# A change to a kernel

A Trainium2 kernel in raw Bass. Each change is traced through the code before it is run; then its result is given, and at the end why.

## The inputs

From the reference program:

~~~python
kernel_name = 'mk_conv_attn_hybrid_d2_conv_nhwc256_76ab5a'
~~~

The reference program's inputs, by name, type and shape:

~~~text
x: float32 [2, 64, 64, 256]
L0_conv_W_lk: float32 [256, 256]
L0_conv_W_rk: float32 [256, 256]
L0_conv_W_lv: float32 [256, 256]
L0_conv_W_rv: float32 [256, 256]
L0_conv_W_out: float32 [256, 256]
L0_conv_ln_agg_g: float32 [256]
L0_conv_ln_agg_b: float32 [256]
L0_conv_W1: float32 [256, 512]
L0_conv_b1: float32 [512]
L0_conv_W2: float32 [512, 256]
L0_conv_b2: float32 [256]
L0_conv_ln2_g: float32 [256]
L0_conv_ln2_b: float32 [256]
L1_attn_Wq: float32 [256, 256]
L1_attn_bq: float32 [256]
L1_attn_Wk: float32 [256, 256]
L1_attn_bk: float32 [256]
L1_attn_Wv: float32 [256, 256]
L1_attn_bv: float32 [256]
L1_ffn_U_i: float32 [256, 256]
L1_ffn_V_i: float32 [256, 256]
L1_ffn_b_i: float32 [256]
L1_ffn_U_f: float32 [256, 256]
L1_ffn_V_f: float32 [256, 256]
L1_ffn_b_f: float32 [256]
L1_ffn_U_c: float32 [256, 256]
L1_ffn_V_c: float32 [256, 256]
L1_ffn_b_c: float32 [256]
L1_ffn_U_o: float32 [256, 256]
L1_ffn_V_o: float32 [256, 256]
L1_ffn_b_o: float32 [256]
~~~

## The kernel

This version passes the check below. Parts that the changes do not touch are left out, as marked.

~~~python
from contextlib import ExitStack
import numpy as np
import concourse.bass as bass
# ... lines 4 to 9 stand in the diff
P = 128
B, N, D = 2, 64, 256
H = 8
DK = D // H
G = 2
HG = H // G
T = N * N
KT = D // P
LN_EPS = 1e-5
class Phase:
    def __init__(self, nc, stack, name):
        self.nc, self.stack, self.name, self.sems = nc, stack, name, []
        stack.callback(self.clear)
    def clear(self):
        with self.nc.Block() as block:
            @block.sync
            def _(sp):
                for sem in self.sems:
                    sp.sem_clear(sem)
    def sb(self, name, shape, dtype=F32):
        return self.stack.enter_context(self.nc.sbuf_tensor(f"{self.name}_{name}", shape, dtype))
    def ps(self, name, shape):
        return self.stack.enter_context(self.nc.psum_tensor(f"{self.name}_{name}", shape, F32))
    def sem(self, name):
# ... lines 34 to 45 stand in the diff
    with ExitStack() as stack:
        ph = Phase(nc, stack, f"sc{b}")
        ident = ph.sb("ident", [P, P])
        wlk = ph.sb("wlk", [P, KT, D])
        wrk = ph.sb("wrk", [P, KT, D])
        lkT = ph.sb("lkT", [P, G, T])
        rkT = ph.sb("rkT", [P, G, T])
        BLK = 512
        NBLK = T // BLK
        with ExitStack() as inner:
# ... lines 56 to 58 left out
            psT = pj.ps("psT", [P, KT, BLK])
            psP = pj.ps("psP", [P, 2 * G, BLK])
            w_in = pj.sem("w_in")
            x_in = [pj.sem(f"x_in{s}") for s in range(2)]
            turned = pj.sem("turned")
# ... lines 64 to 66 left out
            start_at_head(nc, [turned, xT_done, projected, stored])
            with nc.Block() as block:
                @block.sync
                def _(sp):
                    sp.dma_start(ident[:, :], ident_d).then_inc(w_in, 16)
                    sp.dma_start(wlk[:, :, :], k_rows(w_lk)).then_inc(w_in, 16)
                    sp.dma_start(wrk[:, :, :], k_rows(w_rk)).then_inc(w_in, 16)
                    xb = x[b].rearrange("x a d -> (x a) d")
                    with sp.Fori(0, NBLK // 2) as i:
                        for s in range(2):
                            n = i * 2 + s
                            sp.wait_ge(turned, HEAD + n - 1)
                            sp.dma_start(xin[:, s], xb[bass.ds(n * BLK, BLK), :].rearrange("(t p) d -> p t d", p=P)).then_inc(x_in[s], 16)
                @block.tensor
                def _(pe):
                    pe.wait_ge(w_in, 48)
                    with pe.Fori(0, NBLK // 2) as i:
                        for s in range(2):
# ... lines 85 to 87 left out
                            for k in range(KT):
                                for t in range(BLK // P):
                                    mm = pe.transpose(psT[:, k, t * P:(t + 1) * P], xin[:, s, t, k * P:(k + 1) * P], ident[:, :])
                            mm.then_inc(turned, 1)
                            pe.wait_ge(xT_done, HEAD + n + 1)
                            for j in range(2 * G):
                                w, g = (wlk, wrk)[j // G], j % G
                                pe.wait_ge(stored, HEAD + (n - 1) * (2 * G) + j + 1)
                                for k in range(KT):
                                    mm = pe.matmul(psP[:, j, :], w[:, k, g * P:(g + 1) * P], xT[:, s, k, :], start=(k == 0), stop=(k == KT - 1))
                                mm.then_inc(projected, 1)
                @block.scalar
                def _(act):
                    with act.Fori(0, NBLK // 2) as i:
                        for s in range(2):
                            n = i * 2 + s
                            act.wait_ge(turned, HEAD + n + 1)
                            act.wait_ge(projected, HEAD + (n - 1) * (2 * G))
                            nc.scalar.copy(xT[:, s], psT[:, :, :]).then_inc(xT_done, 1)
                @block.vector
                def _(dve):
                    with dve.Fori(0, NBLK // 2) as i:
                        for s in range(2):
                            n = i * 2 + s
                            for j in range(2 * G):
                                dst = (lkT, rkT)[j // G]
                                dve.wait_ge(projected, HEAD + n * (2 * G) + j + 1)
                                nc.vector.tensor_copy(dst[:, j % G, bass.ds(n * BLK, BLK)], psP[:, j, :]).then_inc(stored, 1)
        with ExitStack() as inner:
# ... lines 117 to 134 left out
            shifted = sm.sem("shifted")
# ... lines 136 to 145 left out
            with nc.Block() as block:
                @block.gpsimd
                def _(pool):
                    with pool.Fori(0, NA // 2) as i:
                        for s in range(2):
                            n = i * 2 + s
                            pool.wait_ge(scored, HEAD + n - 1)
                            for g in range(G):
                                nc.gpsimd.tensor_copy(lks[:, s, g], lk_v[:, g, bass.ds(n * AB, AB), :]).then_inc(lk_cut, 1)
                @block.tensor
                def _(pe):
                    with pe.Fori(0, NA // 2) as i:
                        for s in range(2):
# ... lines 159 to 162 left out
                            for a in range(AB):
                                for g in range(G):
                                    for h in range(HG):
                                        r = slice(h * DK, (h + 1) * DK)
                                        mm = pe.matmul(psS[g * N:(g + 1) * N, s, h, a * N:(a + 1) * N], lks[r, s, g, a, :], rks[r, s, g, a, :],
                                                       start=True, stop=True, tile_position=(h * DK, g * N))
                            mm.then_inc(scored, 1)
# ... lines 170 to 221 left out
def mix_phase(nc, b, x, w_lv, w_rv, ident_d, sel_d, mask_d, att, o_d):
    with ExitStack() as stack:
        ph = Phase(nc, stack, f"mx{b}")
        ident = ph.sb("ident", [P, P])
# ... lines 226 to 231 left out
        with ExitStack() as inner:
            rp = Phase(nc, inner, f"rp{b}")
            psT = rp.ps("psT", [P, 2, 512])
            psR = rp.ps("psR", [P, 2, 512])
            w_in = rp.sem("w_in")
            x_in = [rp.sem(f"x_in{s}") for s in range(2)]
            turned = rp.sem("turned")
# ... lines 239 to 256 left out
                    def turn(n, s, i):
                        pe.wait_ge(x_in[s], i * 32 + 32)
                        pe.wait_ge(xT_done, HEAD + n - 1)
                        for k in range(KT):
                            mm = pe.transpose(psT[:, s, k * P:(k + 1) * P], xin[:, s, k * P:(k + 1) * P], ident[:, :])
                        mm.then_inc(turned, 1)
# ... lines 263 to 293 left out
        with ExitStack() as inner:
            mp = Phase(nc, inner, f"mp{b}")
            YB = 8
            NYB = N // YB
            ZS = 4
# ... lines 299 to 303 left out
            Z = mp.sb("Z", [P, ZS, YB, D])
            cut = mp.sb("cut", [P, 2, 4, D])
            oS = mp.sb("oS", [P, 2, D])
            psT = mp.ps("psT", [P, 512])
# ... lines 308 to 313 left out
            zeroed = mp.sem("zeroed")
            psO_clear = mp.sem("psO_clear")
            turned = mp.sem("turned")
# ... lines 317 to 336 left out
                    def load(n, s):
                        sp.wait_ge(turned, HEAD + n - 1)
                        sp.dma_start(xin[:, s, :], x[b, bass.ds(n * 2, 2)].rearrange("x a d -> (x a) d")).then_inc(x_in[s], 16)
                        sp.wait_ge(gathered, HEAD + (n - 1) * NQ)
                        for c in range(2):
                            sp.dma_start(pair[c * N:(c + 1) * N, s, c], att[b, bass.ds(n * 2 + c, 1)].rearrange("o a (h y) -> (o a) h y", y=N)).then_inc(a_in[s], 16)
# ... lines 343 to 356 left out
                    def turn(n, s, r):
                        pe.wait_ge(x_in[s], r * 16 + 16)
                        pe.wait_ge(xT_done, HEAD + n)
                        for k in range(KT):
                            mm = pe.transpose(psT[:, k * P:(k + 1) * P], xin[:, s, k * P:(k + 1) * P], ident[:, :])
                        mm.then_inc(turned, 1)
# ... lines 363 to 388 left out
                    def step(n, s, r, first=False, last=False):
                        for c in range(NQ):
                            if c == 0:
                                pe.wait_ge(a_in[s], r * 32 + 32)
                            mix(n, s, c)
                            if c > 0:
                                gather(n, c - 1)
                            elif not first:
                                gather(n - 1, NQ - 1)
                            if c == 1 and not last:
                                turn(n + 1, 1 - s, r + s)
                            if c == 2 and not last:
                                lv(n + 1, 1 - s)
                        if last:
                            gather(n, NQ - 1)
# ... lines 404 to 436 left out
                    def step(n, s, r, first=False, last=False):
                        cut_heads(n, 0)
                        if not first:
                            keep_o(n - 1, 1 - s, r)
                        cut_heads(n, 1)
                        if not last:
                            keep_xT(n + 1, 1 - s)
                        cut_heads(n, 2)
                        if not last:
                            keep_lv(n + 1, 1 - s)
                        cut_heads(n, 3)
# ... lines 448 to 488 left out
        ph = Phase(nc, stack, "de")
        ident = ph.sb("ident", [P, P])
# ... lines 491 to 498 left out
        hT = ph.sb("hT", [P, 2, KT, P])
# ... lines 500 to 518 left out
        w_in = ph.sem("w_in")
# ... lines 520 to 569 left out
                def turn(dst, src, blocks, done):
                    for k in range(blocks):
                        mm = pe.transpose(dst[:, k * P:(k + 1) * P], src[:, k * P:(k + 1) * P], ident[:, :])
                    mm.then_inc(done, 1)
                def product(dst, lhsT, w, blocks, done):
                    for k in range(blocks):
                        mm = pe.matmul(dst, lhsT[:, k, :], w[:, k, :], start=(k == 0), stop=(k == blocks - 1))
                    mm.then_inc(done, 1)
# ... lines 578 to 701 left out
def attention_phase(nc, b, t_d, xlT_d, wqT, bq, wkT, bk, wvT, bv, ident_d, t2_d):
    NT = T // P
    BLK = 512
    NBLK = T // BLK
    KB = BLK // P
    with ExitStack() as stack:
        ph = Phase(nc, stack, f"at{b}")
        ident = ph.sb("ident", [P, P])
# ... lines 710 to 720 left out
            w_in = pj.sem("w_in")
# ... lines 722 to 778 left out
        with ExitStack() as inner:
# ... lines 780 to 782 left out
            S = ap.sb("S", [P, 2, NBLK, BLK])
# ... lines 784 to 790 left out
            tin = ap.sb("tin", [P, 2, D])
            t2 = ap.sb("t2", [P, 2, D])
            psS = ap.ps("psS", [P, 4, BLK])
            psT = ap.ps("psT", [P, 2, BLK])
# ... lines 795 to 802 left out
            shifted = ap.sem("shifted")
            exped = ap.sem("exped")
            turned = ap.sem("turned")
# ... lines 806 to 820 left out
            with nc.Block() as block:
                @block.sync
                def _(sp):
                    def load(n, s):
                        sp.wait_ge(added, HEAD + n - 1)
                        sp.dma_start(tin[:, s, :], t_d[b, bass.ds(n * P, P), :]).then_inc(t_in[s], 16)
                    def save(n, s):
                        sp.wait_ge(added, HEAD + n + 1)
                        sp.dma_start(t2_d[b, bass.ds(n * P, P), :], t2[:, s, :]).then_inc(t2_out[s], 16)
# ... lines 830 to 847 left out
                def _(pe):
                    def score(n, s, c):
# ... lines 850 to 852 left out
                        for k in range(KT):
                            mm = pe.matmul(psS[:, c % 4, :], qs[:, s, k, :], kT[:, k, c * BLK:(c + 1) * BLK], start=(k == 0), stop=(k == KT - 1))
                        mm.then_inc(scored, 1)
                    def turn(n, s, c):
                        pe.wait_ge(exped, HEAD + n * C + c + 1)
                        pe.wait_ge(pT_kept, HEAD + n * C + c - 1)
                        for t in range(KB):
                            mm = pe.transpose(psT[:, c % 2, t * P:(t + 1) * P], S[:, s, c, t * P:(t + 1) * P], ident[:, :])
                        mm.then_inc(turned, 1)
                    def weigh(n, s, c):
# ... lines 863 to 865 left out
                        for t in range(KB):
                            mm = pe.matmul(psO[:, s, 0:D], pT[:, c % 2, t, :], v[:, c * KB + t, :],
                                           start=(c == 0 and t == 0), stop=(c == C - 1 and t == KB - 1))
                        mm.then_inc(weighed, 1)
                    def body(n, s, r, ahead):
                        for step in range(C + 4):
                            if ahead and step < C:
                                score(n + 1, 1 - s, step)
                            if 3 <= step < C + 3:
                                turn(n, s, step - 3)
                            if 4 <= step:
                                weigh(n, s, step - 4)
# ... lines 878 to 881 left out
                def _(act):
# ... lines 883 to 890 left out
                    def body(n, s, r, ahead):
                        exponent(n, s, 0)
                        for c in range(C):
                            if c + 1 < C:
                                exponent(n, s, c + 1)
                            if ahead:
                                keep(n + 1, 1 - s, c)
# ... lines 898 to 901 left out
                def _(dve):
                    def most(n, s, c):
                        dve.wait_ge(kept, HEAD + n * C + c + 1)
                        nc.vector.tensor_reduce(mx[:, s, c:c + 1], S[:, s, c, :], AX_X, ALU.max).then_inc(maxed, 1)
                    def bias(n, s):
# ... lines 907 to 909 left out
                        nc.vector.tensor_scalar(shift[:, s, :], top[:, s, :], -SCALE, None, ALU.mult).then_inc(shifted, 1)
                    def keep_pT(n, s, c):
                        dve.wait_ge(turned, HEAD + n * C + c + 1)
                        dve.wait_ge(weighed, HEAD + n * C + c - 1)
                        nc.vector.tensor_copy(pT[:, c % 2], psT[:, c % 2, :].rearrange("p (t q) -> p t q", t=KB)).then_inc(pT_kept, 1)
                    def finish(n, s, r):
                        nc.vector.tensor_reduce(den[:, s, :], part[:, s, :], AX_X, ALU.add).then_inc(summed, 1)
# ... lines 917 to 920 left out
                        dve.wait_ge(t_in[s], r * 16 + 16)
                        dve.wait_ge(t2_out[s], HEAD + r * 16)
                        nc.vector.scalar_tensor_tensor(out=t2[:, s, :], in0=psO[:, s, 0:D], scalar=rden[:, s, :], in1=tin[:, s, :],
                                                       op0=ALU.mult, op1=ALU.add).then_inc(added, 1)
                    def body(n, s, r, ahead):
                        for step in range(C + 3):
                            if ahead and step < C:
                                most(n + 1, 1 - s, step)
                                if step == C - 1:
                                    bias(n + 1, 1 - s)
                            if step >= 3:
                                keep_pT(n, s, step - 3)
                        finish(n, s, r)
# ... lines 934 to 937 left out
def gates_phase(nc, t2_d, u, bg, ident_d, xg_d):
    NT = B * T // P
    GW = 3 * D
    with ExitStack() as stack:
        ph = Phase(nc, stack, "ga")
        ident = ph.sb("ident", [P, P])
# ... lines 944 to 946 left out
        tin = ph.sb("tin", [P, 2, D])
        xl = ph.sb("xl", [P, 2, D])
        xT = ph.sb("xT", [P, 2, KT, P])
        xg = ph.sb("xg", [P, 2, GW])
# ... lines 951 to 954 left out
        psT = ph.ps("psT", [P, 2, 512])
        psG = ph.ps("psG", [P, 2, 1024])
        w_in, eps_set, passed = ph.sem("w_in"), ph.sem("eps_set"), ph.sem("passed")
        t_in = [ph.sem(f"t_in{s}") for s in range(2)]
        g_out = [ph.sem(f"g_out{s}") for s in range(2)]
        stated, aggregated, rooted, inverted, normed, turned, xT_kept, made, biased = (
            ph.sem(n) for n in "stated aggregated rooted inverted normed turned xT_kept made biased".split())
        start_at_head(nc, [stated, aggregated, rooted, inverted, normed, turned, xT_kept, made, biased] + g_out)
        loads = [(ident[:, :], ident_d)] + [(w[:, :, j * D:(j + 1) * D], k_rows(u[j])) for j in range(3)] + [
            (bias[:, j * D:(j + 1) * D], bg[j].rearrange("(o n) -> o n", o=1).broadcast_to([P, D])) for j in range(3)]
        def iterations(eng, body):
            for i in range(4):
                body(i, i % 2, i // 2, lambda k, i=i: i - 2 * k >= 0)
            with eng.Fori(2, NT // 2) as r:
                for s in range(2):
                    body(r * 2 + s, s, r, lambda k: True)
            for i in range(NT, NT + 4):
                body(i, i % 2, i // 2, lambda k, i=i: i - 2 * k < NT)
        with nc.Block() as block:
            @block.sync
            def _(sp):
                for dst, src in loads:
                    sp.dma_start(dst, src).then_inc(w_in, 16)
                def body(i, s, r, live):
                    if live(0):
                        sp.wait_ge(normed, HEAD + i - 1)
                        sp.dma_start(tin[:, s, :], t2_d.rearrange("b t d -> (b t) d")[bass.ds(i * P, P), :]).then_inc(t_in[s], 16)
                    if live(2):
                        n = i - 4
                        sp.wait_ge(biased, HEAD + n + 1)
                        sp.dma_start(xg_d.rearrange("b t d -> (b t) d")[bass.ds(n * P, P), :], xg[:, s, :]).then_inc(g_out[s], 16)
                iterations(sp, body)
# ... lines 987 to 989 left out
            def _(pe):
                def body(i, s, r, live):
                    if live(1):
# ... lines 993 to 995 left out
                        for k in range(KT):
                            mm = pe.transpose(psT[:, s, k * P:(k + 1) * P], xl[:, s, k * P:(k + 1) * P], ident[:, :])
                        mm.then_inc(turned, 1)
                    if live(2):
# ... lines 1000 to 1002 left out
                        for lo, hi in ((0, 512), (512, GW)):
                            for k in range(KT):
                                mm = pe.matmul(psG[:, s, lo:hi], xT[:, s, k, :], w[:, k, lo:hi], start=(k == 0), stop=(k == KT - 1))
                        mm.then_inc(made, 1)
                pe.wait_ge(w_in, 16 * len(loads))
                iterations(pe, body)
            @block.scalar
            def _(act):
                def body(i, s, r, live):
                    if live(0):
                        act.wait_ge(aggregated, HEAD + i + 1)
                        nc.scalar.activation(std[:, s, :], mv[:, s, 1:2], ACT.Sqrt, bias=eps[:, :]).then_inc(rooted, 1)
                    if live(1):
                        n = i - 2
                        act.wait_ge(turned, HEAD + n + 1)
                        act.wait_ge(made, HEAD + n - 1)
                        nc.scalar.copy(xT[:, s], psT[:, s, 0:D].rearrange("p (k t) -> p k t", k=KT)).then_inc(xT_kept, 1)
                act.wait_ge(eps_set, 1)
                iterations(act, body)
            @block.vector
            def _(dve):
                def body(i, s, r, live):
                    if live(0):
                        dve.wait_ge(t_in[s], r * 16 + 16)
                        nc.vector.bn_stats(stats[:, s, :], tin[:, s]).then_inc(stated, 1)
                        dve.wait_ge(stated, HEAD + i + 1)
                        dve.sem_inc(passed, 1)
                        nc.vector.bn_aggr(mv[:, s, :], stats[:, s, :]).then_inc(aggregated, 1)
                    if live(2):
                        n = i - 4
                        dve.wait_ge(made, HEAD + n + 1)
                        dve.wait_ge(g_out[s], HEAD + (r - 2) * 16)
                        nc.vector.tensor_tensor(xg[:, s, :], psG[:, s, 0:GW], bias[:, :], ALU.add).then_inc(biased, 1)
                    if live(0):
                        dve.wait_ge(rooted, HEAD + i + 1)
                        nc.vector.reciprocal(rstd[:, s, :], std[:, s, :]).then_inc(inverted, 1)
                        dve.wait_ge(inverted, HEAD + i + 1)
                        dve.wait_ge(turned, HEAD + i - 1)
                        nc.vector.tensor_scalar(xl[:, s, :], tin[:, s, :], mv[:, s, 0:1], rstd[:, s, :], ALU.subtract, ALU.mult).then_inc(normed, 1)
                nc.vector.memset(eps[:, :], LN_EPS).then_inc(eps_set, 1)
# ... lines 1043 to 1281 stand in the diff
    mask = np.zeros((P, H), np.float32)
    for j in range(4):
        for xx in range(2):
            for h in range(H):
                p = 32 * j + 8 * xx + h
                mask[p, h] = 1.0
                for q in range(4):
                    sel[p, q, 8 * q + 2 * j + xx] = 1.0
    return {"ident": ident, "sel": sel, "mask": mask}
# ... lines 1291 to 1293 left out
def build(nc, aps, out, kind):
    att = nc.dram_tensor("att", (B, N, N, H * N), F32, kind=kind).ap()
    o_d = nc.dram_tensor("o", (B, N // 2, 2 * N, D), F32, kind=kind).ap()
    t_d = nc.dram_tensor("t", (B, T, D), F32, kind=kind).ap()
    xlT_d = nc.dram_tensor("xlT", (KT, P, B * T), F32, kind=kind).ap()
    t2_d = nc.dram_tensor("t2", (B, T, D), F32, kind=kind).ap()
    xg_d = nc.dram_tensor("xg", (B, T, 3 * D), F32, kind=kind).ap()
    x, ident = aps["x"], aps["ident"]
    w = {n: aps["L0_conv_" + n] for n in _L0}
    for b in range(B):
        scores_phase(nc, b, x, w["W_lk"], w["W_rk"], ident, att)
    for b in range(B):
        mix_phase(nc, b, x, w["W_lv"], w["W_rv"], ident, aps["sel"], aps["mask"], att, o_d)
    dense_phase(nc, x, o_d, w["W_out"], w["ln_agg_g"], w["ln_agg_b"], w["W1"], w["b1"], w["W2"], w["b2"], w["ln2_g"], w["ln2_b"], ident, t_d, xlT_d)
    for b in range(B):
        attention_phase(nc, b, t_d, xlT_d, aps["WqT"], aps["L1_attn_bq"], aps["WkT"], aps["L1_attn_bk"], aps["WvT"], aps["L1_attn_bv"], ident, t2_d)
    gates_phase(nc, t2_d, [aps["L1_ffn_U_" + g] for g in _GATES], [aps["L1_ffn_b_" + g] for g in _GATES], ident, xg_d)
    recurrent_phase(nc, xg_d, [aps["L1_ffn_V_" + g] for g in _GATES], ident, t2_d, out)
def kernel(**inputs):
# ... lines 1313 to 1315 left out
    from concourse.bass_utils import run_bass_kernel_spmd as _run
    given = {n: _np.ascontiguousarray(inputs[n]) for n in ["x"] + ["L0_conv_" + n for n in _L0] + ["L1_attn_" + n for n in _L1]
             + ["L1_ffn_" + m + "_" + g for m in ("U", "V", "b") for g in _GATES]}
    for n in ("q", "k", "v"):
        given[f"W{n}T"] = _np.ascontiguousarray(inputs[f"L1_attn_W{n}"].T)
    given.update(constants())
    nc = _bacc.Bacc("TRN2", target_bir_lowering=False, num_devices=1)
    arrays, aps = {}, {}
    for name, a in given.items():
# ... lines 1325 to 1330 stand in the diff
~~~

## The check

Each version is built for the chip and then run in the instruction-level simulator with its race detector on. The run must end, and the outputs must be finite and agree with the reference within bounds. A version can fail by a data race, a semaphore race, a deadlock, NaN or inf, wrong values, a read of memory that it has not written, or a refusal by the build. The simulator fills memory that was never written with NaN and refuses most reads of bytes that still belong to an earlier tile.

## Change 1, to the kernel above

~~~diff
--- before.py
+++ after.py
@@ -4,6 +4,7 @@
 from concourse import mybir
 F32 = mybir.dt.float32
 I32 = mybir.dt.int32
+F32R = mybir.dt.float32r
 ALU = mybir.AluOpType
 ACT = mybir.ActivationFunctionType
 AX_X = mybir.AxisListType.X
@@ -34,12 +35,12 @@
         self.sems.append(self.stack.enter_context(self.nc.semaphore(f"{self.name}_{name}")))
         return self.sems[-1]
 HEAD = 32
-def start_at_head(nc, sems):
+def start_at_head(nc, sems, head=HEAD):
     with nc.Block() as block:
         @block.sync
         def _(sp):
             for sem in sems:
-                sp.sem_inc(sem, HEAD)
+                sp.sem_inc(sem, head)
 def k_rows(w):
     return w.rearrange("(k p) n -> p k n", p=P)
 def scores_phase(nc, b, x, w_lk, w_rk, ident_d, att):
@@ -1043,239 +1044,250 @@
                 dve.wait_ge(w_in, 16 * len(loads))
                 iterations(dve, body)
 def recurrent_phase(nc, xg_d, v_d, ident_d, t2_d, out):
-    CHUNKS = P // B
-    L = T // CHUNKS
-    WARM = 48
+    L = T // P
     SAME = 2.0 ** -18
     GW = 3 * D
+    TURNS = (L + 1, L)
     with ExitStack() as stack:
         ph = Phase(nc, stack, "re")
         ident = ph.sb("ident", [P, P])
         w = ph.sb("w", [P, KT, GW])
-        hT = ph.sb("hT", [P, 2, KT, P])
-        h = ph.sb("h", [P, 2, D])
-        c = ph.sb("c", [P, 2, D])
-        hc = ph.sb("hc", [P, 2, D])
-        ig = ph.sb("ig", [P, 2, D])
-        tc = ph.sb("tc", [P, 2, D])
-        z = ph.sb("z", [P, 2, GW])
-        gate = ph.sb("gate", [P, 2, GW])
-        xg = ph.sb("xg", [P, 2, GW])
-        tin = ph.sb("tin", [P, 2, D])
-        os = ph.sb("os", [P, 2, D])
-        start = ph.sb("start", [P, 2, D])
-        shifted = ph.sb("shifted", [P, 2, D])
-        gap = ph.sb("gap", [P, 2 * D])
+        w_hi = ph.sb("w_hi", [P, KT, GW], F32R)
+        w_lo = ph.sb("w_lo", [P, KT, GW], F32R)
+        h_hi = ph.sb("h_hi", [P, B, KT, P], F32R)
+        h_lo = ph.sb("h_lo", [P, B, KT, P], F32R)
+        h = ph.sb("h", [P, B, D])
+        c = ph.sb("c", [P, B, D])
+        hc = ph.sb("hc", [P, B, D])
+        ig = ph.sb("ig", [P, B, D])
+        tc = ph.sb("tc", [P, B, D])
+        z = ph.sb("z", [P, B, GW])
+        gate = ph.sb("gate", [P, B, GW])
+        xg = ph.sb("xg", [P, B, 2, GW])
+        tin = ph.sb("tin", [P, B, 2, D])
+        os = ph.sb("os", [P, B, 2, D])
+        start = ph.sb("start", [P, 2, B, D])
+        moved = ph.sb("moved", [P, 2, B, D])
+        gap = ph.sb("gap", [P, 2 * B * D])
         most = ph.sb("most", [P, 1])
         most1 = ph.sb("most1", [1, 1])
         again = ph.sb("again", [1, 1], I32)
-        psA = ph.ps("psA", [P, 512])
-        psB = ph.ps("psB", [P, 512])
-        psT = ph.ps("psT", [P, 512])
+        number = ph.sb("number", [1, 1], I32)
+        psA = [ph.ps(f"psA{g}", [P, 512]) for g in range(B)]
+        psB = [ph.ps(f"psB{g}", [P, 512]) for g in range(B)]
+        psT = [ph.ps(f"psT{g}", [P, 512]) for g in range(B)]
         psM = ph.ps("psM", [P, 512])
         sem = ph.sem
         w_in = sem("w_in")
-        xg_in = [sem(f"xg_in{s}") for s in range(2)]
-        t_in = [sem(f"t_in{s}") for s in range(2)]
-        outed = [sem(f"outed{s}") for s in range(2)]
+        xg_in = [[sem(f"xg_in{g}{s}") for s in range(2)] for g in range(B)]
+        t_in = [[sem(f"t_in{g}{s}") for s in range(2)] for g in range(B)]
+        outed = [[sem(f"outed{g}{s}") for s in range(2)] for g in range(B)]
         ends_in = sem("ends_in")
-        q = {n: sem(n) for n in ("ig_made o_made turned hT_kept ig_added o_added i_ready g_ready o_ready ig_ready c_ready "
-                                 "tanh_ready h_ready hc_ready os_ready started cleared gapped gap_max gap_turned gap_most judged decided").split()}
+        per_group = ("ig_made o_made turned hi_ready hT_ready ig_added o_added i_ready g_ready o_ready ig_ready c_ready "
+                     "tanh_ready h_ready hc_ready os_ready").split()
+        q = [{n: sem(f"{n}{g}") for n in per_group} for g in range(B)]
+        w_hi_ready, w_lo_ready, zeroed, started, gapped, gap_max, gap_turned, gap_most, judged, decided = (
+            sem(n) for n in "w_hi_ready w_lo_ready zeroed started gapped gap_max gap_turned gap_most judged decided".split())
         seen = {e: sem(f"seen_{e}") for e in ("sp", "pe", "act", "dve", "pool")}
-        start_at_head(nc, list(q.values()) + list(seen.values()) + xg_in + t_in + outed + [ends_in])
-        x_rows = xg_d.rearrange("b (n s) d -> (b n) s d", s=L)
-        t_rows = t2_d.rearrange("b (n s) d -> (b n) s d", s=L)
-        out_rows = out.rearrange("b x y d -> (b x y) d").rearrange("(r s) d -> r s d", s=L)
-        def sweeps(eng, name, sweep):
-            with eng.Fori(0, CHUNKS) as k:
-                eng.wait_ge(q["decided"], HEAD + k + 1)
-                eng.sem_inc(seen[name], 1)
-                more = eng.value_load(again[0:1, 0:1], min_val=0, max_val=1)
-                with eng.If(more > 0):
-                    sweep(k)
-                if name == "dve":
-                    eng.sem_inc(q["decided"], 1)
+        start_at_head(nc, [d["os_ready"] for d in q], HEAD + L)
+        start_at_head(nc, [v for l in t_in + outed for v in l], HEAD + L // 2 * 16)
+        start_at_head(nc, [v for d in q for n, v in d.items() if n != "os_ready"] + [v for l in xg_in for v in l]
+                      + [ends_in, zeroed, started, gapped, gap_max, gap_turned, gap_most, judged, decided])
+        rows = lambda a: a.rearrange("b (n s) d -> b n s d", s=L)
+        x_rows, t_rows, out_rows = rows(xg_d), rows(t2_d), rows(out.rearrange("b x y d -> b (x y) d"))
+        def at(v, step):
+            return v[:, bass.ds(step, 1), :].rearrange("n o d -> n (o d)")
+        def runs(eng, name, run):
+            run(0, False)
+            eng.wait_ge(decided, HEAD + 1)
+            with eng.While(lambda: eng.value_load(again[0:1, 0:1], min_val=0, max_val=1) > 0):
+                k = eng.value_load(number[0:1, 0:1], min_val=1, max_val=P + 1)
+                run(k, True)
+                if name != "dve":
+                    eng.wait_ge(decided, k + 1 + HEAD)
+                    eng.sem_inc(seen[name], 1)
+        def steps(eng, body, first=0):
+            with eng.Fori(first, L // 2) as r:
+                for s in range(2):
+                    body(r * 2 + s, s, r)
         with nc.Block() as block:
             @block.sync
             def _(sp):
-                def load(count, s, step, full, r):
-                    sp.wait_ge(q["o_added"], HEAD + count - 1)
-                    sp.dma_start(xg[:, s, :], x_rows[:, bass.ds(step, 1), :].rearrange("r o d -> r (o d)")).then_inc(xg_in[s], 16)
+                def load(k, g, n, s, full):
+                    sp.wait_ge(q[g]["o_added"], k * L + n - 1 + HEAD)
+                    sp.dma_start(xg[:, g, s, :], at(x_rows[g], n)).then_inc(xg_in[g][s], 16)
                     if full:
-                        sp.wait_ge(q["os_ready"], HEAD + count - WARM - 1)
-                        sp.dma_start(tin[:, s, :], t_rows[:, bass.ds(step, 1), :].rearrange("r o d -> r (o d)")).then_inc(t_in[s], 16)
-                def save(count, s, step):
-                    sp.wait_ge(q["os_ready"], HEAD + count - WARM + 1)
-                    sp.dma_start(out_rows[:, bass.ds(step, 1), :].rearrange("r o d -> r (o d)"), os[:, s, :]).then_inc(outed[s], 16)
-                def move_ends(steps):
-                    sp.wait_ge(q["h_ready"], HEAD + steps)
-                    sp.wait_ge(q["cleared"], HEAD + 1)
-                    last = 1
-                    for j, buf in enumerate((h, c)):
-                        for b in range(B):
-                            lo, hi = b * CHUNKS, (b + 1) * CHUNKS
-                            sp.dma_start(shifted[lo + 1:hi, j, :], buf[lo:hi - 1, last, :]).then_inc(ends_in, 16)
-                def prepare():
-                    sp.dma_start(ident[:, :], ident_d).then_inc(w_in, 16)
-                    for j in range(3):
-                        sp.dma_start(w[:, :, j * D:(j + 1) * D], k_rows(v_d[j])).then_inc(w_in, 16)
-                def warm():
-                    with sp.Fori(0, WARM // 2) as i:
-                        for s in range(2):
-                            load(i * 2 + s, s, i * 2 + s + L - WARM, False, i)
-                    move_ends(WARM)
-                def sweep(k):
-                    base = k * L + WARM
-                    load(base, 0, 0, True, None)
-                    load(base + 1, 1, 1, True, None)
-                    with sp.Fori(0, L // 2 - 1) as i:
-                        for s in range(2):
-                            save(base + i * 2 + s, s, i * 2 + s)
-                            load(base + i * 2 + s + 2, s, i * 2 + s + 2, True, None)
+                        sp.wait_ge(q[g]["os_ready"], k * L + n - 1 + HEAD)
+                        sp.dma_start(tin[:, g, s, :], at(t_rows[g], n)).then_inc(t_in[g][s], 16)
+                def save(k, g, n, s):
+                    sp.wait_ge(q[g]["os_ready"], k * L + n + 1 + HEAD)
+                    sp.dma_start(at(out_rows[g], n), os[:, g, s, :]).then_inc(outed[g][s], 16)
+                def run(k, full):
                     for s in range(2):
-                        save(base + L - 2 + s, s, L - 2 + s)
-                    move_ends(base + L)
-                    for s in range(2):
-                        sp.wait_ge(outed[s], (k * (L // 2) + L // 2) * 16 + HEAD)
-                    sp.sem_inc(seen["sp"], 1)
-                prepare()
-                warm()
-                sweeps(sp, "sp", sweep)
+                        for g in range(B):
+                            load(k, g, s, s, full)
+                    with sp.Fori(0, L // 2 - 1) as r:
+                        for s in range(2):
+                            for g in range(B):
+                                if full:
+                                    save(k, g, r * 2 + s, s)
+                                load(k, g, r * 2 + s + 2, s, full)
+                    if full:
+                        for s in range(2):
+                            for g in range(B):
+                                save(k, g, L - 2 + s, s)
+                    for g in range(B):
+                        sp.wait_ge(q[g]["h_ready"], k * (L + 1) + L + 1 + HEAD)
+                        for j, buf in enumerate((h, c)):
+                            sp.dma_start(moved[1:P, j, g, :], buf[0:P - 1, g, :]).then_inc(ends_in, 16)
+                    if full:
+                        for g in range(B):
+                            for s in range(2):
+                                sp.wait_ge(outed[g][s], (k + 1) * (L // 2) * 16 + HEAD)
+                                sp.sem_inc(seen["sp"], 1)
+                sp.dma_start(ident[:, :], ident_d).then_inc(w_in, 16)
+                for j in range(3):
+                    sp.dma_start(w[:, :, j * D:(j + 1) * D], k_rows(v_d[j])).then_inc(w_in, 16)
+                sp.wait_ge(zeroed, HEAD + 2)
+                runs(sp, "sp", run)
             @block.tensor
             def _(pe):
-                def turn(src):
+                def turn(g):
                     for j in range(KT):
-                        mm = pe.transpose(psT[:, j * P:(j + 1) * P], src[:, j * P:(j + 1) * P], ident[:, :])
-                    mm.then_inc(q["turned"], 1)
-                def step(count, turns, s):
-                    pe.wait_ge(q["hT_kept"], HEAD + turns + 1)
-                    for dst, lo, hi, done in ((psA, 0, 512, "ig_made"), (psB, 512, GW, "o_made")):
-                        for j in range(KT):
-                            mm = pe.matmul(dst[:, 0:hi - lo], hT[:, s, j, :], w[:, j, lo:hi], start=(j == 0), stop=(j == KT - 1))
-                        mm.then_inc(q[done], 1)
-                    pe.wait_ge(q["h_ready"], HEAD + count + 1)
-                    turn(h[:, s])
-                def prepare():
-                    pe.wait_ge(w_in, 64)
-                def warm():
-                    pe.wait_ge(q["started"], HEAD + 1)
-                    turn(start[:, 0])
-                    with pe.Fori(0, WARM // 2) as i:
-                        for s in range(2):
-                            step(i * 2 + s, i * 2 + s, s)
-                def sweep(k):
-                    pe.wait_ge(q["hT_kept"], k * (L + 1) + WARM + 1 + HEAD)
-                    turn(start[:, 0])
-                    with pe.Fori(0, L // 2) as i:
-                        for s in range(2):
-                            step(k * L + WARM + i * 2 + s, k * (L + 1) + WARM + 1 + i * 2 + s, s)
-                    pe.wait_ge(q["gap_max"], HEAD + k + 1)
-                    pe.transpose(psM[0:1, 0:P], most[:, :], ident[:, :]).then_inc(q["gap_turned"], 1)
-                prepare()
-                warm()
-                sweeps(pe, "pe", sweep)
+                        mm = pe.transpose(psT[g][:, j * P:(j + 1) * P], h[:, g, j * P:(j + 1) * P], ident[:, :])
+                    mm.then_inc(q[g]["turned"], 1)
+                def product(g, dst, lo, hi, done):
+                    terms = [(a, b, j) for j in range(KT) for a, b in ((h_hi, w_hi), (h_hi, w_lo), (h_lo, w_hi))]
+                    for i, (a, b, j) in enumerate(terms):
+                        mm = pe.matmul(dst[:, 0:hi - lo], a[:, g, j, :], b[:, j, lo:hi], start=(i == 0), stop=(i == len(terms) - 1))
+                    mm.then_inc(q[g][done], 1)
+                def run(k, full):
+                    def step(n, s, r):
+                        for g in range(B):
+                            o = 1 - g
+                            pe.wait_ge(q[g]["hT_ready"], k * TURNS[g] + n + 1 + HEAD)
+                            product(g, psA[g], 0, 512, "ig_made")
+                            pe.wait_ge(q[o]["h_ready"], k * (L + 1) + n + (1, 2)[g] + HEAD)
+                            turn(o)
+                            product(g, psB[g], 512, GW, "o_made")
+                    pe.wait_ge(q[0]["h_ready"], k * (L + 1) + 1 + HEAD)
+                    turn(0)
+                    steps(pe, step)
+                    if full:
+                        pe.wait_ge(gap_max, HEAD + k)
+                        pe.transpose(psM[0:1, 0:P], most[:, :], ident[:, :]).then_inc(gap_turned, 1)
+                pe.wait_ge(w_in, 64)
+                pe.wait_ge(w_lo_ready, 1)
+                runs(pe, "pe", run)
             @block.scalar
             def _(act):
-                def keep_hT(turns, s):
-                    act.wait_ge(q["turned"], HEAD + turns + 1)
-                    nc.scalar.copy(hT[:, s], psT[:, 0:D].rearrange("p (k t) -> p k t", k=KT)).then_inc(q["hT_kept"], 1)
-                def step(count, turns, s):
-                    act.wait_ge(q["ig_added"], HEAD + count + 1)
-                    nc.scalar.activation(gate[:, s, 0:D], z[:, s, 0:D], ACT.Sigmoid).then_inc(q["i_ready"], 1)
-                    nc.scalar.activation(gate[:, s, D:2 * D], z[:, s, D:2 * D], ACT.Tanh).then_inc(q["g_ready"], 1)
-                    act.wait_ge(q["o_added"], HEAD + count + 1)
-                    nc.scalar.activation(gate[:, s, 2 * D:GW], z[:, s, 2 * D:GW], ACT.Sigmoid).then_inc(q["o_ready"], 1)
-                    act.wait_ge(q["c_ready"], HEAD + count + 1)
-                    nc.scalar.activation(tc[:, s], c[:, s], ACT.Tanh).then_inc(q["tanh_ready"], 1)
-                    keep_hT(turns + 1, 1 - s)
-                def warm():
-                    keep_hT(0, 0)
-                    with act.Fori(0, WARM // 2) as i:
-                        for s in range(2):
-                            step(i * 2 + s, i * 2 + s, s)
-                def sweep(k):
-                    keep_hT(k * (L + 1) + WARM + 1, 0)
-                    with act.Fori(0, L // 2) as i:
-                        for s in range(2):
-                            step(k * L + WARM + i * 2 + s, k * (L + 1) + WARM + 1 + i * 2 + s, s)
-                warm()
-                sweeps(act, "act", sweep)
+                def run(k, full):
+                    def tanh_c(g, n):
+                        act.wait_ge(q[g]["c_ready"], k * (L + 1) + n + 2 + HEAD)
+                        nc.scalar.activation(tc[:, g], c[:, g], ACT.Tanh).then_inc(q[g]["tanh_ready"], 1)
+                    def keep_hi(g, n):
+                        act.wait_ge(q[g]["turned"], k * TURNS[g] + n + 1 + HEAD)
+                        nc.scalar.copy(h_hi[:, g], psT[g][:, 0:D].rearrange("p (k t) -> p k t", k=KT)).then_inc(q[g]["hi_ready"], 1)
+                    def step(n, s, r, first=False):
+                        for g in range(B):
+                            o = 1 - g
+                            if not (first and g == 0):
+                                tanh_c(o, n - 1 + g)
+                            keep_hi(o, n + g)
+                            act.wait_ge(q[g]["ig_added"], k * L + n + 1 + HEAD)
+                            nc.scalar.activation(gate[:, g, 0:D], z[:, g, 0:D], ACT.Sigmoid).then_inc(q[g]["i_ready"], 1)
+                            nc.scalar.activation(gate[:, g, D:2 * D], z[:, g, D:2 * D], ACT.Tanh).then_inc(q[g]["g_ready"], 1)
+                            act.wait_ge(q[g]["o_added"], k * L + n + 1 + HEAD)
+                            nc.scalar.activation(gate[:, g, 2 * D:GW], z[:, g, 2 * D:GW], ACT.Sigmoid).then_inc(q[g]["o_ready"], 1)
+                    keep_hi(0, 0)
+                    step(0, 0, 0, first=True)
+                    step(1, 1, 0)
+                    steps(act, step, 1)
+                    tanh_c(1, L - 1)
+                runs(act, "act", run)
             @block.vector
             def _(dve):
-                def step(count, r, s):
-                    dve.wait_ge(xg_in[s], (r + 1) * 16 + HEAD)
-                    dve.wait_ge(q["ig_made"], HEAD + count + 1)
-                    nc.vector.tensor_tensor(z[:, s, 0:512], psA[:, :], xg[:, s, 0:512], ALU.add).then_inc(q["ig_added"], 1)
-                    dve.wait_ge(q["o_made"], HEAD + count + 1)
-                    nc.vector.tensor_tensor(z[:, s, 512:GW], psB[:, 0:GW - 512], xg[:, s, 512:GW], ALU.add).then_inc(q["o_added"], 1)
-                    dve.wait_ge(q["g_ready"], HEAD + count + 1)
-                    nc.vector.tensor_tensor(ig[:, s], gate[:, s, 0:D], gate[:, s, D:2 * D], ALU.mult).then_inc(q["ig_ready"], 1)
-                    dve.wait_ge(q["hc_ready"], HEAD + count + 1)
-                    dve.wait_ge(q["ig_ready"], HEAD + count + 1)
-                    nc.vector.tensor_tensor(c[:, s], ig[:, s], hc[:, s], ALU.add).then_inc(q["c_ready"], 1)
-                    dve.wait_ge(q["tanh_ready"], HEAD + count + 1)
-                    nc.vector.tensor_tensor(h[:, s], gate[:, s, 2 * D:GW], tc[:, s], ALU.mult).then_inc(q["h_ready"], 1)
-                def prepare():
-                    nc.vector.memset(start[:, :, :], 0.0).then_inc(q["started"], 1)
-                    nc.vector.memset(shifted[:, :, :], 0.0).then_inc(q["cleared"], 1)
-                def warm():
-                    with dve.Fori(0, WARM // 2) as i:
-                        for s in range(2):
-                            step(i * 2 + s, i, s)
-                    dve.wait_ge(ends_in, HEAD + 64)
-                    nc.vector.tensor_copy(start[:, :, :], shifted[:, :, :]).then_inc(q["started"], 1)
-                    dve.wait_ge(q["started"], HEAD + 2)
-                    nc.vector.memset(again[:, :], 1).then_inc(q["decided"], 1)
-                def sweep(k):
-                    with dve.Fori(0, L // 2) as i:
-                        for s in range(2):
-                            step(k * L + WARM + i * 2 + s, k * (L // 2) + i + WARM // 2, s)
-                    dve.wait_ge(ends_in, k * 64 + 128 + HEAD)
-                    nc.vector.tensor_tensor(gap[:, :], shifted[:, :, :].rearrange("p j d -> p (j d)"), start[:, :, :].rearrange("p j d -> p (j d)"),
-                                            ALU.subtract).then_inc(q["gapped"], 1)
-                    dve.wait_ge(q["gapped"], HEAD + k + 1)
-                    nc.vector.tensor_reduce(most[:, :], gap[:, :], AX_X, ALU.max, apply_absolute_value=True).then_inc(q["gap_max"], 1)
-                    nc.vector.tensor_copy(start[:, :, :], shifted[:, :, :]).then_inc(q["started"], 1)
-                    dve.wait_ge(q["gap_turned"], HEAD + k + 1)
-                    nc.vector.tensor_reduce(most1[:, :], psM[0:1, 0:P], AX_X, ALU.max).then_inc(q["gap_most"], 1)
-                    dve.wait_ge(q["gap_most"], HEAD + k + 1)
-                    nc.vector.tensor_scalar(again[:, :], most1[:, :], SAME, None, ALU.is_gt).then_inc(q["judged"], 1)
-                    dve.wait_ge(q["judged"], HEAD + k + 1)
-                    dve.sem_inc(seen["dve"], 1)
-                prepare()
-                warm()
-                sweeps(dve, "dve", sweep)
+                def run(k, full):
+                    def cell(g, n):
+                        dve.wait_ge(q[g]["hc_ready"], k * (L + 1) + n + 1 + HEAD)
+                        dve.wait_ge(q[g]["ig_ready"], k * L + n + 1 + HEAD)
+                        nc.vector.tensor_tensor(c[:, g], ig[:, g], hc[:, g], ALU.add).then_inc(q[g]["c_ready"], 1)
+                        if full:
+                            dve.wait_ge(q[g]["os_ready"], k * L + n + HEAD)
+                        dve.wait_ge(q[g]["tanh_ready"], k * L + n + 1 + HEAD)
+                        nc.vector.tensor_tensor(h[:, g], gate[:, g, 2 * D:GW], tc[:, g], ALU.mult).then_inc(q[g]["h_ready"], 1)
+                    def keep_lo(g, n):
+                        dve.wait_ge(q[g]["hi_ready"], k * TURNS[g] + n + 1 + HEAD)
+                        nc.vector.tensor_tensor(h_lo[:, g], psT[g][:, 0:D].rearrange("p (k t) -> p k t", k=KT), h_hi[:, g],
+                                                ALU.subtract).then_inc(q[g]["hT_ready"], 1)
+                    def step(n, s, r, first=False):
+                        for g in range(B):
+                            o = 1 - g
+                            if not (first and g == 0):
+                                cell(o, n - 1 + g)
+                            dve.wait_ge(xg_in[g][s], (k * (L // 2) + r + 1) * 16 + HEAD)
+                            dve.wait_ge(q[g]["ig_made"], k * L + n + 1 + HEAD)
+                            nc.vector.tensor_tensor(z[:, g, 0:512], psA[g][:, :], xg[:, g, s, 0:512], ALU.add).then_inc(q[g]["ig_added"], 1)
+                            keep_lo(o, n + g)
+                            dve.wait_ge(q[g]["o_made"], k * L + n + 1 + HEAD)
+                            nc.vector.tensor_tensor(z[:, g, 512:GW], psB[g][:, 0:GW - 512], xg[:, g, s, 512:GW], ALU.add).then_inc(q[g]["o_added"], 1)
+                            dve.wait_ge(q[g]["g_ready"], k * L + n + 1 + HEAD)
+                            nc.vector.tensor_tensor(ig[:, g], gate[:, g, 0:D], gate[:, g, D:2 * D], ALU.mult).then_inc(q[g]["ig_ready"], 1)
+                    for g in range(B):
+                        dve.wait_ge(q[g]["hc_ready"], k * (L + 1) + HEAD)
+                        dve.wait_ge(q[g]["os_ready"], k * L + HEAD)
+                        nc.vector.tensor_copy(c[:, g], start[:, 1, g]).then_inc(q[g]["c_ready"], 1)
+                        nc.vector.tensor_copy(h[:, g], start[:, 0, g]).then_inc(q[g]["h_ready"], 1)
+                    keep_lo(0, 0)
+                    step(0, 0, 0, first=True)
+                    step(1, 1, 0)
+                    steps(dve, step, 1)
+                    cell(1, L - 1)
+                    dve.wait_ge(ends_in, k * 64 + 64 + HEAD)
+                    if full:
+                        flat = "p j g d -> p (j g d)"
+                        nc.vector.tensor_tensor(gap[:, :], moved[:, :, :, :].rearrange(flat), start[:, :, :, :].rearrange(flat),
+                                                ALU.subtract).then_inc(gapped, 1)
+                        dve.wait_ge(gapped, HEAD + k)
+                        nc.vector.tensor_reduce(most[:, :], gap[:, :], AX_X, ALU.max, apply_absolute_value=True).then_inc(gap_max, 1)
+                        dve.wait_ge(gap_max, HEAD + k)
+                    nc.vector.tensor_copy(start[:, :, :, :], moved[:, :, :, :]).then_inc(started, 1)
+                    if full:
+                        dve.wait_ge(gap_turned, HEAD + k)
+                        nc.vector.tensor_reduce(most1[:, :], psM[0:1, 0:P], AX_X, ALU.max).then_inc(gap_most, 1)
+                        dve.wait_ge(gap_most, HEAD + k)
+                        nc.vector.tensor_scalar(again[:, :], most1[:, :], SAME, None, ALU.is_gt)
+                    else:
+                        nc.vector.memset(again[:, :], 1)
+                    dve.wait_ge(started, k + 2 + HEAD)
+                    nc.vector.tensor_scalar(number[:, :], number[:, :], 1, None, ALU.add).then_inc(judged, 1)
+                    dve.wait_ge(judged, k + 1 + HEAD)
+                    dve.sem_inc(decided, 1)
+                nc.vector.memset(start[:, :, :, :], 0.0).then_inc(started, 1)
+                nc.vector.memset(number[:, :], 0).then_inc(zeroed, 1)
+                nc.vector.memset(moved[:, :, :, :], 0.0).then_inc(zeroed, 1)
+                dve.wait_ge(w_in, 64)
+                nc.vector.tensor_copy(w_hi[:, :, :], w[:, :, :]).then_inc(w_hi_ready, 1)
+                dve.wait_ge(w_hi_ready, 1)
+                nc.vector.tensor_tensor(w_lo[:, :, :], w[:, :, :], w_hi[:, :, :], ALU.subtract).then_inc(w_lo_ready, 1)
+                runs(dve, "dve", run)
             @block.gpsimd
             def _(pool):
-                def product(hv, cv, s):
-                    nc.gpsimd.tensor_tensor(hc[:, s], hv, cv, ALU.mult).then_inc(q["hc_ready"], 1)
-                def warm():
-                    pool.wait_ge(q["started"], HEAD + 1)
-                    product(start[:, 0], start[:, 1], 0)
-                    with pool.Fori(0, WARM // 2 - 1) as i:
-                        for s in range(2):
-                            pool.wait_ge(q["h_ready"], HEAD + i * 2 + s + 1)
-                            product(h[:, s], c[:, s], 1 - s)
-                    pool.wait_ge(q["h_ready"], HEAD + WARM - 1)
-                    product(h[:, 0], c[:, 0], 1)
-                def sweep(k):
-                    def give(i, s):
-                        pool.wait_ge(t_in[s], (k * (L // 2) + i + 1) * 16 + HEAD)
-                        pool.wait_ge(outed[s], (k * (L // 2) + i) * 16 + HEAD)
-                        nc.gpsimd.tensor_tensor(os[:, s], h[:, s], tin[:, s], ALU.add).then_inc(q["os_ready"], 1)
-                    product(start[:, 0], start[:, 1], 0)
-                    with pool.Fori(0, L // 2 - 1) as i:
-                        for s in range(2):
-                            pool.wait_ge(q["h_ready"], k * L + WARM + i * 2 + s + 1 + HEAD)
-                            product(h[:, s], c[:, s], 1 - s)
-                            give(i, s)
-                    pool.wait_ge(q["h_ready"], k * L + WARM + L - 1 + HEAD)
-                    product(h[:, 0], c[:, 0], 1)
-                    give(L // 2 - 1, 0)
-                    pool.wait_ge(q["h_ready"], k * L + WARM + L + HEAD)
-                    give(L // 2 - 1, 1)
-                warm()
-                sweeps(pool, "pool", sweep)
+                def run(k, full):
+                    def product(g, n):
+                        pool.wait_ge(q[g]["h_ready"], k * (L + 1) + n + 1 + HEAD)
+                        nc.gpsimd.tensor_tensor(hc[:, g], h[:, g], c[:, g], ALU.mult).then_inc(q[g]["hc_ready"], 1)
+                    def step(n, s, r):
+                        for g in range(B):
+                            product(g, n + 1)
+                            if full:
+                                pool.wait_ge(t_in[g][s], (k * (L // 2) + r + 1) * 16 + HEAD)
+                                pool.wait_ge(outed[g][s], (k * (L // 2) + r) * 16 + HEAD)
+                                nc.gpsimd.tensor_tensor(os[:, g, s], h[:, g], tin[:, g, s], ALU.add).then_inc(q[g]["os_ready"], 1)
+                    for g in range(B):
+                        product(g, 0)
+                    steps(pool, step)
+                runs(pool, "pool", run)
 def constants():
     ident = np.eye(P, dtype=np.float32)
     sel = np.zeros((P, 4, 32), np.float32)
@@ -1325,6 +1337,6 @@
         arrays[f"in_{name}"] = a
         aps[name] = nc.dram_tensor(f"in_{name}", a.shape, _mybir.dt.from_np(a.dtype), kind="ExternalInput").ap()
     out = nc.dram_tensor("out_0", (B, N, N, D), _mybir.dt.float32, kind="ExternalOutput").ap()
-    build(nc, aps, out, "Internal")
+    build(nc, aps, out, "ExternalOutput")
     r = _run(nc, [arrays], core_ids=[0])
     return r.results[0]["out_0"]
~~~

### Trace

1. Hunks in order.
 - Hunk 1 adds the name `F32R`.
 - Hunk 2 gives `start_at_head` a `head` argument, default HEAD=32.
 - Hunk 3 rewrites `recurrent_phase`: one group per batch, L=32, chunks as 128 partitions. New buffers are w_hi/w_lo, h_hi/h_lo (F32R), moved, number and gap; PSUM has psA, psB and psT per group plus psM; there are 32 group semaphores, and `runs` uses a While.
 - Hunk 4 makes the scratch DRAM tensors `ExternalOutput`.

2. Space and shapes. PSUM holds 2*3+1 = 7 banks of 8, each tile one bank. SBUF: three weight tiles of 6144 bytes, xg 12288, z and gate 6144 each, the rest 2 to 4 KiB each, near 80 KiB. Semaphores: 32+12+10+5+2 = 61 of the 256 on the core, of which some are reserved. `rows(a)` gives [2,128,32,d] and `at(x_rows[g], n)` gives [128,768], matching `xg[:, g, s, :]`. All of this fits.

3. New operands. `tensor_copy(w_hi, w)` writes float32r, and w_lo = w - w_hi follows after `wait_ge(w_hi_ready, 1)`. keep_lo reads psT (PSUM) and h_hi (SBUF): one PSUM tensor input, as the Trainium skill's PSUM page demands for VectorE. GpSimd's tensor instructions touch only h, c, hc, tin and os, never PSUM. Matmuls are [128,128] by 512 or 256, both operands F32R, into F32 PSUM. The value is hi*hi + hi*lo + lo*hi, so only lo*lo is dropped. No illegality is visible; the Trainium skill does not give the rounding of float32r.

4. Is `start` read before it is written? Its memset precedes the w_hi copy on the same queue, and DVE waits on w_hi_ready before run 0. VectorE is strict FIFO, so a later instruction's completion covers the memset. `number` and `moved` are covered likewise; sp also waits `zeroed >= HEAD+2`, which needs both memsets. Partition 0 of `moved` stays zero, the proper start of each batch.

5. Turns per run. PE issues turn(0), then in step n: A0, turn(1) index n, B0, A1, turn(0) index n+1, B1. Group 0 has 33 turns and group 1 has 32, so TURNS=(33,32) agrees. ACT: keep_hi(0,0), then keep_hi(1,n), keep_hi(0,n+1). DVE keep_lo has the same order. The counts match in runs 0 and 1.

6. Deadlock, first trip, k=0.
 - PE waits h_ready0 >= 33, met by the initial copy. keep_hi and keep_lo give hT_ready0=33, then A0 runs. h_ready1 >= 33 is met, turn(1) and B0 follow.
 - DVE z0 needs xg_in 48, given by the first load. ACT serves keep_hi(1,0) before the gates, and DVE does keep_lo(1,0) after z0. g_ready0 releases ig0.
 - For g=1, DVE cell(0,0) needs hc_ready0 33 from product(0,0) and tanh_ready0 33. ACT does tanh_c(0,0) there, waiting c_ready 34 (initial plus this cell). h_ready0 becomes 34, exactly PE's wait `n + (1, 2)[g]` for turn(0).
 - Step 1: cell(1,0), tanh_c(1,0), h_ready1 = 34, and PE waits 0*33+1+1+32 = 34.
 - Middle n=10: the same with +10. Last n=31: turn(0) index 32 follows cell(0,31); cell(1,31) pairs with `tanh_c(1, L - 1)`. No cycle.

7. Do sp and pool stall a full run? os_ready starts at HEAD+32 and t_in/outed at HEAD+256. In run 1, pool waits t_in (16+0+1)*16+32 = 304 = 288+16 and outed 288; both can be met. sp's save n=0 waits os_ready 65; load n=2 waits o_added 65, the second sum's predecessor reader, and os_ready 65. os for group 1, n=0 needs cell(1,0), issued at step 1 before any need of xg for n=2; n=1 is preloaded. At the end outed is awaited at 2*256+32 = 544, the exact total. This flows.

8. Overwrites of h and c. Cell n waits hc_ready n+1 (pool read), earlier tanh_ready (ACT's read of c), and os_ready k*32+n (pool's os read). PE's read of the old h ends before keep_lo, which DVE has issued before the cell. At run start DVE waits hc_ready k*33 and os_ready k*32; the DMA reads of h and c were awaited through ends_in k*64+64, all four DMAs. Ordered.

9. Overwrites of h_hi, h_lo and PSUM. keep_hi(0,n+1) waits on a turn issued after B0 of step n; the tensor-engine page says matmuls complete in program order. keep_hi(1,n) waits on a turn after B1 of step n-1. psA/psB are rewritten after hT_ready, incremented by DVE after it read the old sums: keep_lo(0,n+1) sits behind both z0 sums, keep_lo(1,n+1) behind step n's g=1. Does ACT meet DVE in psT? keep_lo waits hi_ready, and the next turn waits hT_ready of the last one. Run boundary: turn(0) waits an h_ready that follows keep_lo(0,32). No bank conflict found.

10. z, gate, tc without an o_ready wait: cell waits tanh_ready, and tanh_c is issued on ACT after that step's o sigmoid; ScalarE is FIFO. The next gate writes wait ig_added or o_added, behind DVE's readers. xg slot reuse waits o_added n-1, behind both sums.

11. The loop control. Run 0 sets again=1 and number=1, waits started 34 (memset plus copy) and judged 33, then decided=33. `again` has no increment of its own, but the number addition behind it on the same FIFO queue carries judged. Run 1: gapped, gap_max, gap_turned at 33, started 35, judged 34, decided 34; the others wait k+1+32 = 34. Can DVE rewrite again or number before an engine has loaded them? PE answers through gap_turned, ACT through tanh_ready, pool through hc_ready, sp through ends_in, all issued after their loads. Closed.

12. Values. Each run starts chunk n at the end of chunk n-1 from the run before; output comes from the last run, whose starts differ from its ends by at most 2^-18. At a fixed point the gap is zero, and with these starts exact convergence needs at most about 128 runs, within max_val 129. Old outputs in DRAM are rewritten only after outed is awaited. Final waits on each engine are followed by a decided or seen increment before the phase's clear. `ExternalOutput` for scratch changes no access; whether every byte of att is written lies in omitted lines.

13. Forecast. No fault is found. The riskiest accesses are h_hi's rewrite by ACT, closed by `act.wait_ge(q[g]["turned"], ...)` behind the products, and DVE's rewrite of `again`/`number`, closed by gap_turned and the data chain. Remaining doubt is builder acceptance of While and float32r. A pass is expected.

Verdict before the run: it passes the check (chance of passing: 77 in 100).

### Result

The version passed the check.

## Why change 1 passed

A near version failed with a data race:

~~~text
RaceCondition: Single-core race (core 0)
WRITE(re_c) without proper synchronization with prior op READ(re_c) which is Pool instruction #693, but this WRITE is only synchronized with Pool instructions through #692.
Prior Instruction I-12013 :  PL TensorTensor wait:S[re_h_ready0]>=R[Pool_tmp_12010] out=[dt.float32@re_hc_set:[[512, 128], [1, 256]]] in=[dt.float32@re_h_set:[[512, 128], [1, 256]], dt.float32@re_c_set:[[512, 128], [1, 256]]] op=AluOpType.mult  update:S[re_hc_ready0]++1
Current Instruction I-11753 : DVE TensorCopy out=[dt.float32@re_c_set:[[512, 128], [1, 256]]] in=[dt.float32@re_start_set+512:[[1024, 128], [1, 256]]]  update:S[re_c_ready0]++1
~~~

From that version to this one:

~~~diff
--- before.py
+++ after.py
@@ -1235,4 +1235,6 @@
                             nc.vector.tensor_tensor(ig[:, g], gate[:, g, 0:D], gate[:, g, D:2 * D], ALU.mult).then_inc(q[g]["ig_ready"], 1)
                     for g in range(B):
+                        dve.wait_ge(q[g]["hc_ready"], k * (L + 1) + HEAD)
+                        dve.wait_ge(q[g]["os_ready"], k * L + HEAD)
                         nc.vector.tensor_copy(c[:, g], start[:, 1, g]).then_inc(q[g]["c_ready"], 1)
                         nc.vector.tensor_copy(h[:, g], start[:, 0, g]).then_inc(q[g]["h_ready"], 1)
~~~

The weak place is the restart of a run. `product(g, n + 1)` on Pool runs to index 32, reading `h` and `c` after the last cell, and no cell consumes that result: `cell(g, 31)` waits only for hc_ready k*33+32+HEAD, that is product 31. DVE then overwrites `c` and `h` from `start`. The line that keeps it right is `dve.wait_ge(q[g]["hc_ready"], k * (L + 1) + HEAD)`, the total of all 33 products of every earlier run.

The near version lacks that line. Its message names the pair: DVE TensorCopy I-11753 writing `re_c`, against Pool TensorTensor I-12013 that reads `re_h` and `re_c` and increments `re_hc_ready0`. "only synchronized with Pool instructions through #692" fits product(1,31), which cell(1,31) awaits, with product(0,32) as #693; that index is likely, since the message prints none.

The second added wait, on `os_ready`, is not tested alone. After a full run sp waits for the last `os_ready` in `save` before it issues the `moved` DMAs, and DVE waits for their `ends_in`, so the code already orders those reads. The deciding rule comes from the message: a write needs a wait that covers the earlier read on another engine.

On a chip. No chip run of this version is shown, and a pass in the simulator leaves that open.

The trace in hindsight. The forecast was right. Step 8 decided it: "At run start DVE waits hc_ready k*33 and os_ready k*32" names both waits that the near version lacks, of which the message points to the one on `hc_ready`, although it does not say that product 32 is the read no cell awaits. Step 13 names other accesses as riskiest.

Two false steps, neither of which bears on the verdict. Step 1 lists `gap` among the new buffers, but the old phase already has it as `[P, 2 * D]`, and the change only widens it. Step 2 says "the rest 2 to 4 KiB each", but `ident` is 512 bytes per partition and `most` 4 bytes. The total near 80 KiB stands.

The recounted waits in steps 5 to 7 and 11 agree with the code. Step 12 rested on left-out lines for `att`; the pass settles that for the simulator, along with the step 13 doubts about While and float32r.

To carry over. When a loop restarts by overwriting state in place, count the other engines' reads to the end of the previous pass, and check that the wait covers the last read even where no later instruction uses its result.
